# A change to a kernel

A Trainium2 kernel in raw Bass. Each change is traced through the code before it is run; then its result is given, and at the end why.

## The inputs

The reference program's inputs, by name, type and shape:

~~~text
x: float32 [2, 1024, 256]
ctx_1024: float32 [2, 77, 256]
mask_BxS2_ik0: int32 [2, 77]
g_xattn: float32 [1]
g_ffn: float32 [1]
L0_xattn_q_w: float32 [256, 256]
L0_xattn_q_b: float32 [256]
L0_xattn_k_w: float32 [256, 256]
L0_xattn_k_b: float32 [256]
L0_xattn_v_w: float32 [256, 256]
L0_xattn_v_b: float32 [256]
L0_ffn_gate_w: float32 [256, 8]
L0_ffn_w1: float32 [8, 256, 1024]
L0_ffn_w2: float32 [8, 1024, 256]
~~~

## The kernel

This version passes the check below. Parts that the changes do not touch are left out, as marked.

~~~python
from contextlib import ExitStack
import concourse.bass as bass
from concourse import mybir
F32 = mybir.dt.float32
F16 = mybir.dt.float16
BF16 = mybir.dt.bfloat16
I32 = mybir.dt.int32
ACT = mybir.ActivationFunctionType
ALU = mybir.AluOpType
AX = mybir.AxisListType
P = 128
MB = 128
# ... lines 13 to 20 left out
def flamingo_moe_block(nc, x, ctxT, mask, g_xattn, g_ffn, wqT, q_b, wkT, k_b, wvT, v_b, gate_w, w1, w2, out):
    B, L, D = x.shape
    LK = mask.shape[1]
    H, HD = 16, D // 16
    E, _, F = w1.shape
    NT = B * L // P
    TB = L // P
    KD = D // P
    KF = F // P
    HG = P // HD
    NG = H // HG
# ... lines 32 to 37 left out
    TAIL = HK - (NC - 1) * P
    VW = HD + 1
# ... lines 40 to 51 stand in the diff
    TOK = slice(D, D + 1)
    WTS = slice(D + 1, RW)
    NS = 4
    CAP = B * L + MB
    DUMP = (E - 1) * CAP + B * L
    GT = UNROLL
# ... lines 58 to 66 left out
    with ExitStack() as ctx:
        def sb(name, shape, dt):
            return ctx.enter_context(nc.sbuf_tensor(name, shape, dt))
# ... lines 70 to 73 left out
        X = sb("X", [P, NT, D], F32)
# ... lines 75 to 84 left out
        qT = sb("qT", [P, 2, 2, NG, P], F16)
        att = sb("att", [P, D], F32)
        xn2T = sb("xn2T", [P, 2, D], F32)
        wqs = sb("wqs", [P, 2, KD, D], F16)
        lent = {"probT": [probT[:, :], 0],
                "prob": [prob[:, :, :].rearrange("p a b -> p (a b)"), 0]}
        def setup_view(n, where="probT"):
            room, o = lent[where]
            lent[where][1] = o + n
            assert o + n <= room.shape[1]
            return room[:, o:o + n]
# ... lines 96 to 99 left out
        spread = setup_view(LK + P)
        maski = setup_view(B * LK).bitcast(I32).rearrange("p (b k) -> p b k", b=B)
        vb = setup_view(D, "prob")
        wq = setup_view(KD * D, "prob").rearrange("p (k n) -> p k n", k=KD)
        kTf = setup_view(NG * B * LK, "prob").rearrange("p (g n) -> p g n", g=NG)
        kTs = setup_view(NG * B * LK, "prob").bitcast(F16).rearrange("p (s g n) -> p s g n", s=2, g=NG)
# ... lines 106 to 122 stand in the diff
        hidS = setup_view(NS * 512, "spare").bitcast(F16).rearrange("p (q s n) -> p q s n", q=NS, s=2)
        xb = rows[:, 0:4, :].rearrange("p (a h) d -> p a h d", a=2)
        xbT = probT[:, 0:4 * D].bitcast(F16).rearrange("p (a n) -> p a n", a=2)
        yb = rows[:, 4:8, 0:D].rearrange("p (a h) d -> p a h d", a=2)
# ... lines 127 to 130 left out
        before = sb("before", [P, P], BF16)
# ... lines 132 to 137 left out
        qb16 = sb("qb16", [P, NG], F32)
        kb = sb("kb", [P, NG], F32)
        gains = sb("gains", [P, 4], F32)
        gffn = sb("gffn", [P, 1], F32)
        iota_i = rows[:, :, :].rearrange("p a d -> p (a d)")[:, 0:2 * NU].bitcast(I32).rearrange("p (s j) -> p s j", s=2)
# ... lines 143 to 145 left out
        rstd1 = sb("rstd1", [P, NT], F32)
        neghalf = sb("neghalf", [P, NT], F32)
# ... lines 148 to 153 stand in the diff
        mv2 = sb("mv2", [P, 2, 2], F32)
        ve2 = sb("ve2", [P, 2, 1], F32)
# ... lines 156 to 167 left out
        blk_w = sb("blk_w", [P, NU], F32)
        sloti = sb("sloti", [P, 2, 2, GT], I32)
        count = sb("count", [P, E], F32)
        desc = sb("desc", [P, E], F32)
        eoff = sb("eoff", [P, E], F32)
        kstep = sb("kstep", [P, NT], F32)
        jstep = sb("jstep", [P, NU], F32)
# ... lines 175 to 187 stand in the diff
        pT = ps("pT", [P, 512])
        pS = ps("pS", [P, 4, 512])
        pP = ps("pP", [P, 2, 512])
        pO = ps("pO", [P, 512])
        pQ = pT[:, NG * P:2 * NG * P]
# ... lines 193 to 234 left out
        q_ps = sem("q_ps")
        q_hi = sem("q_hi")
        q_lo = sem("q_lo")
# ... lines 238 to 251 left out
        xn2_ready = sem("xn2_ready")
        xbT_hi = sem("xbT_hi")
        held_made = sem("held_made")
# ... lines 255 to 260 left out
        w_lo = sem("w_lo")
        w_lo_v = sem("w_lo_v")
# ... lines 263 to 268 left out
        slots_ready = sem("slots_ready")
# ... lines 270 to 272 left out
        final_done = sem("final_done")
# ... lines 274 to 289 left out
        row_meta = sem("row_meta")
        meta_done = sem("meta_done")
# ... lines 292 to 302 left out
        def by_pool(j):
            return sum(pool_makes(n) for n in range(j + 1))
        def by_vector(j):
            return 2 * (j + 1) - by_pool(j)
        def live(t):
            return not isinstance(t, int) or 0 <= t < NT
# ... lines 309 to 314 left out
        def _(sp):
# ... lines 316 to 323 left out
            for c in range(1, 4):
                sp.dma_start(X[:, c * n:(c + 1) * n, :], xr[:, c * n:(c + 1) * n, :]).then_inc(x_in[c], 16)
# ... lines 326 to 340 left out
            for t in range(NT):
                sp.wait_ge(x1_done, t + 1)
                sp.dma_start(outr[:, t, :], X[:, t, :]).then_inc(x1_sent, 16)
            r = sp.alloc_register("row")
            def load_rows(i):
                if i > 1:
                    sp.wait_ge(xbT_ps, i - 1)
                    sp.wait_ge(meta_done, 3 * (i - 1))
                for h, n in enumerate(units[i]):
                    sp.reg_load(r, blk_r[0:1, n:n + 1])
                    sp.dma_start(xb[:, i % 2, h, :].bitcast(I32), xs[at(sp.snap(r, min_val=0, max_val=DUMP), MB), :]).then_inc(xb_in[i % 2], 16)
# ... lines 352 to 362 stand in the diff
            sp.wait_ge(blk_ready, 3)
            sp.wait_ge(rows_late, 32 * GT)
            for i in range(EP, NJ):
                load_rows(i)
            sp.wait_ge(x1_sent, 16 * NT)
            for a in range(2):
                sp.wait_ge(y_out[a], sent[NJ - 1 if (NJ - 1) % 2 == a else NJ - 2])
        @block.gpsimd
        def _(pool):
            pool.memset(ident[:, :], 0.0).then_inc(const_made, 1)
            pool.memset(ident16[:, :], 0.0).then_inc(const_made, 1)
            pool.memset(neghalf[:, :], -0.5).then_inc(const_made, 1)
# ... lines 375 to 407 left out
            pool.iota(iota_i[:, 0, :], pattern=[[MB, NU]], base=0, channel_multiplier=0).then_inc(chunk_made, 1)
            pool.iota(iota_i[:, 1, :], pattern=[[1, NU]], base=0, channel_multiplier=0).then_inc(chunk_made, 1)
            pool.wait_ge(chunk_made, nsp + 2 * NC + 3)
            pool.tensor_copy(kstep[:, :], iota_i[:, 0, 0:NT]).then_inc(chunk_made, 1)
            pool.tensor_copy(jstep[:, :], iota_i[:, 1, :]).then_inc(chunk_made, 1)
            pool.tensor_scalar(desc[:, :], iota_i[:, 1, 0:E], -1.0, float(E), ALU.mult, ALU.add).then_inc(chunk_made, 1)
            pool.tensor_scalar(eoff[:, :], iota_i[:, 1, 0:E], float(CAP), None, ALU.mult).then_inc(chunk_made, 1)
            pool.tensor_scalar(eoffd[:, :], iota_i[0:1, 1, 0:E], float(CAP), -float(DUMP), ALU.mult, ALU.add).then_inc(chunk_made, 1)
            pool.tensor_copy(estep[:, :], iota_i[0:1, 1, 0:E]).then_inc(chunk_made, 1)
            pool.tensor_copy(rstep[:, :], iota_i[0:1, 0, :]).then_inc(chunk_made, 1)
            pool.iota(tokens[:, :], pattern=[[P, NT]], base=0, channel_multiplier=1).then_inc(tokens_made, 1)
            def inverse_deviation(c):
# ... lines 420 to 423 left out
                pool.tensor_tensor(rstd1[:, q], ve1[:, q], neghalf[:, q], ALU.pow).then_inc(rstd1_done, 1)
                pool.tensor_scalar(nmean1[:, q], mv1[:, q, 0], -1.0, None, ALU.mult).then_inc(nmean1_done, 1)
                pool.wait_ge(rstd1_done, c + 1)
                pool.wait_ge(nmean1_done, c + 1)
                pool.tensor_tensor(shift1[:, q], nmean1[:, q], rstd1[:, q], ALU.mult).then_inc(shift1_done, 1)
# ... lines 429 to 431 left out
            for g in range(NG):
                for h in range(2):
                    pool.tensor_tensor(
                        kbd[:, 1, g, h, :].rearrange("p (j k) -> p j k", j=2),
# ... lines 436 to 443 stand in the diff
                pool.affine_select(out=upto[:, :, :], in_=upto[:, :, :], compare_op=ALU.is_ge, fill=0.0, base=0,
                                   pattern=[[1, E], [-1, E]], channel_multiplier=0).then_inc(zero_made, 1)
                pool.iota(zrows[:, TOK].bitcast(I32), pattern=[[0, 1]], base=B * L, channel_multiplier=1).then_inc(zero_made, 1)
            def stand_in_sent():
# ... lines 448 to 455 stand in the diff
            def deviation(s, u):
                t, a = s - 3, (u + 1) % 2
                if live(t):
                    pool.wait_ge(mv2_done, t + 1)
                    if some(t - 1):
                        pool.wait_ge(xn2_ready, t - 1)
# ... lines 462 to 470 stand in the diff
                    pool.wait_ge(row_meta, grp * 2 + 2)
                    if grp > 0:
# ... lines 473 to 484 stand in the diff
                    scatter(3, grp)
# ... lines 486 to 493 stand in the diff
                    for c in (1, 0)[:pool_makes(j)]:
                        for n in range(0, F, PIECE):
                            ins = pool.tensor_tensor(W[:, j * 2 + c, 1, n:n + PIECE], Wf[:, j * 2 + c + AHEAD, n:n + PIECE],
                                                     W[:, j * 2 + c, 0, n:n + PIECE], ALU.subtract)
                        ins.then_inc(w_lo, 1)
# ... lines 499 to 501 left out
            for i in range(NJ):
# ... lines 503 to 509 stand in the diff
                        in_=yb[:, i % 2, h, :], in_offset=None, compute_op=ALU.add).then_inc(y_out[i % 2], 16)
        @block.scalar
        def _(act):
            act.dma_start(qb[:, :], q_b).then_inc(small_in, 16)
            act.dma_start(kb[:, :], k_b).then_inc(small_in, 16)
            act.dma_start(gains[:, 0:1], g_xattn.rearrange("(o d) -> o d", o=1).broadcast_to([P, 1])).then_inc(gains_in, 16)
            act.dma_start(gains[:, 1:2], g_ffn.rearrange("(o d) -> o d", o=1).broadcast_to([P, 1])).then_inc(gains_in, 16)
            act.dma_start(maski[:, :, :], mask.rearrange("(o b) k -> o b k", o=1).broadcast_to([P, B, LK])).then_inc(mask_in, 16)
            act.dma_start(gate[:, :, :], gate_w.rearrange("(k p) e -> p k e", p=P)).then_inc(gate_in, 16)
            act.wait_ge(gains_in, 32)
            act.activation(gains[:, 2:4], gains[:, 0:2], ACT.Tanh).then_inc(tanh_done, 1)
            act.wait_ge(small_in, 32)
            act.activation(qb16[:, :], qb[:, :], ACT.Copy, scale=QSCALE).then_inc(qb_done, 1)
            act.wait_ge(wq_in, 16)
            act.activation(wqs[:, 0, :, :], wq[:, :, :], ACT.Copy, scale=QSCALE).then_inc(wq_hi, 1)
# ... lines 525 to 528 left out
            act.wait_ge(k_sb, NG)
# ... lines 530 to 538 left out
            def step(s, u, grp):
# ... lines 540 to 573 left out
                if live(j):
                    act.wait_ge(w_in[j % 2], j * 8 + 16 - j % 2 * 8)
                    if j >= AHEAD // 2:
                        act.wait_ge(w_lo, by_pool(j - AHEAD // 2))
                        if by_vector(j - AHEAD // 2) > 0:
                            act.wait_ge(w_lo_v, by_vector(j - AHEAD // 2))
                    weight_high(j, 1)
                    weight_high(j, 0)
                if grp is not None and u == 1:
                    act.wait_ge(gap_ready, grp + 1)
                    act.activation(rv["odds"][:, :], rv["gap"][:, :], ACT.Exp).then_inc(exp_ready, 1)
                t, a = s - 2, u % 2
                if live(t):
                    act.wait_ge(shift_done, t * 2 + 2)
                    act.activation(prob[:, a, :], prob[:, a, :], ACT.Exp,
                                   scale=float(HD) ** -0.5 / QSCALE).then_inc(prob_ready, 1)
                t, a = s, u % 2
                if live(t):
                    act.wait_ge(q_ps, t + 1)
                    if some(t - 1):
                        act.wait_ge(s_ps, t - 1)
                    for g in range(NG):
                        act.activation(qT[:, a, 0, g, :], pQ[:, g * P:(g + 1) * P], ACT.Identity,
                                       bias=qb16[:, g:g + 1]).then_inc(q_hi, 1)
# ... lines 598 to 600 left out
                if live(j) and pool_makes(j):
                    act.wait_ge(w_hi, j * 2 + 2)
                    for c in (1, 0)[:pool_makes(j)]:
                        last = act.activation(Wf[:, j * 2 + c + AHEAD, :], Wf[:, j * 2 + c + AHEAD, :],
# ... lines 605 to 610 stand in the diff
                    if n + 1 > NS:
                        act.wait_ge(h_lo, n + 1 - NS)
                    act.activation(hid[:, n % NS, :], hbank[n % NS][:, 0:512], ACT.Gelu_apprx_tanh,
                                   scale=1.0 / WSCALE).then_inc(h_act, 1)
            def y_copy(i):
                if i == 0:
                    act.wait_ge(rows_late, 32 * GT)
                act.wait_ge(h_used, first_step[i + 1])
# ... lines 619 to 625 stand in the diff
                n = len(units[i]) * D
                act.wait_ge(xbT_ps, i + 1)
# ... lines 628 to 640 left out
        def _(pe):
# ... lines 642 to 666 left out
            def step(s, u, grp):
# ... lines 668 to 755 left out
                if live(t):
                    b = batch_of(pe, t)
                    if isinstance(t, int) and t == 0:
                        pe.wait_ge(kbd_done, B * NG * 2)
                        pe.wait_ge(mask_done, 1)
                    pe.wait_ge(q_lo, NG * (t + 1))
# ... lines 762 to 767 left out
                    for qs, ks in ((0, 0), (0, 1), (1, 0)):
                        for g in range(NG):
                            for r in range(RG):
                                mm = pe.matmul(pS[:, r, g * PW:(g + 1) * PW], qT[r * 32:(r + 1) * 32, a, qs, g, :],
                                               kbd[r * 32:(r + 1) * 32, at(b), g, ks, :].rearrange("p o n -> p (o n)"),
                                               start=False, stop=(qs == 1 and g == NG - 1))
                    mm.then_inc(s_ps, 1)
            attention_steps(pe, step)
# ... lines 776 to 782 stand in the diff
                if i > 1:
                    pe.wait_ge(xbT_sb, i - 1)
                for h in range(len(units[i])):
                    for k in range(KD):
                        mm = pe.transpose(tbank[i % 2][:, k * w + h * P:k * w + (h + 1) * P],
# ... lines 788 to 801 stand in the diff
                    if s + 1 > NS:
                        pe.wait_ge(h_act, s + 1 - NS)
                    for m in range(per):
                        f = (s - first_step[i]) * per + m
                        for n, (k, ws, xp) in enumerate([(k, ws, xp) for k in range(KD)
# ... lines 807 to 810 left out
                    mm.then_inc(h_ps, 1)
# ... lines 812 to 818 stand in the diff
                    pe.wait_ge(h_lo, s + 1)
                    for m in range(per):
                        f = (s - first_step[i]) * per + m
                        for hp, ws in ((0, 0), (1, 0), (0, 1)):
                            for h in range(len(units[i])):
# ... lines 824 to 841 left out
        def _(dve):
# ... lines 843 to 914 left out
            def share_out(g, t0):
                R, V = rt, rv
                base = g * ROUTE
                n = SELECT
                def done(ins):
                    nonlocal n
                    n += 1
                    ins.then_inc(route_done, 1)
                def after():
                    dve.wait_ge(route_done, base + n)
                oh1 = chosen[:, 0, at(t0, GT), :]
                oh2 = chosen[:, 1, at(t0, GT), :]
                dve.wait_ge(exp_ready, g + 1)
                done(dve.tensor_scalar(V["ws"][:, :], V["odds"][:, :], 1.0, None, ALU.add))
                after()
                done(dve.reciprocal(V["rws"][:, :], V["ws"][:, :]))
                after()
                dve.tensor_scalar(comb[:, 0, :], V["rws"][:, :], gffn[:, 0:1], None, ALU.mult).then_inc(first_share, 1)
                done(dve.scalar_tensor_tensor(out=comb[:, 1, :], in0=V["odds"][:, :], scalar=gffn[:, 0:1],
                                              in1=V["rws"][:, :], op0=ALU.mult, op1=ALU.mult))
                assert n == SHARE, n
                dve.wait_ge(first_share, g + 1)
                dve.tensor_tensor(R["w1"][:, :, :], oh1, wide(comb[:, 0, :]), ALU.mult).then_inc(share_done, 1)
                after()
                dve.tensor_tensor(R["w2"][:, :, :], oh2, wide(comb[:, 1, :]), ALU.mult).then_inc(share_done, 1)
            def give_slots(g, t0):
                R = rt
                base = g * ROUTE
                n = SHARE
                oh1 = chosen[:, 0, at(t0, GT), :]
                oh2 = chosen[:, 1, at(t0, GT), :]
                def done(ins):
                    nonlocal n
                    n += 1
                    ins.then_inc(route_done, 1)
                def after():
                    dve.wait_ge(route_done, base + n)
                dve.wait_ge(rank_ps, g + 1)
                dve.wait_ge(s_ps, min(t0 + 2 * UNROLL + 1, NT))
                done(dve.tensor_tensor(R["rank"][:, :, :], pR[:, 0:GT * E].rearrange("p (t e) -> p t e", t=GT),
                                       count[:, :].rearrange("p (o e) -> p o e", o=1).broadcast_to([P, GT, E]), ALU.add))
                after()
                dve.tensor_tensor(count[:, :], pR[:, GT * E:(GT + 1) * E], count[:, :], ALU.add).then_inc(rank_used, 1)
                dve.wait_ge(rank_used, g + 1)
                done(dve.tensor_tensor(R["rank"][:, :, :], R["rank"][:, :, :],
                                       eoff[:, :].rearrange("p (o e) -> p o e", o=1).broadcast_to([P, GT, E]), ALU.add))
                after()
                done(dve.tensor_tensor(R["s1"][:, :, :], R["rank"][:, :, :], oh1, ALU.mult))
                done(dve.tensor_tensor(R["s2"][:, :, :], R["rank"][:, :, :], oh2, ALU.mult))
                after()
                done(dve.tensor_reduce(slot[:, 0, :], R["s1"][:, :, :], AX.X, ALU.add))
                done(dve.tensor_reduce(slot[:, 1, :], R["s2"][:, :, :], AX.X, ALU.add))
                rec = rows[:, g % 2 * GT:(g % 2 + 1) * GT, :]
                dve.wait_ge(share_done, g * 2 + 2)
                dve.wait_ge(tokens_made, 1)
                dve.tensor_copy(rec[:, :, TOK].bitcast(I32), tokens[:, at(t0, GT)].rearrange("p (t o) -> p t o", o=1)).then_inc(row_meta, 1)
                dve.tensor_tensor(rec[:, :, WTS], R["w1"][:, :, :], R["w2"][:, :, :], ALU.add).then_inc(row_meta, 1)
                after()
                dve.tensor_scalar(sloti[:, g % 2, :, :], slot[:, :, :], 0.0, None, ALU.add).then_inc(slots_ready, 1)
                assert n == ROUTE, n
            def block_diagonal_keys():
                dve.wait_ge(kT_lo, 1)
                dve.wait_ge(pair_made, 1)
                for g in range(NG):
                    for h in range(2):
                        dve.tensor_tensor(
                            kbd[:, 0, g, h, :].rearrange("p (j k) -> p j k", j=2),
                            kTs[:, h, g, 0:LK].rearrange("p (o k) -> p o k", o=1).broadcast_to([P, 2, LK]),
                            pairm[:, :, :].broadcast_to([P, 2, LK]), ALU.mult).then_inc(kbd_done, 1)
                dve.wait_ge(mask_in, 16)
                dve.tensor_scalar(maskrow[:, :, 0, :], maski[:, :, :],
                                  0.0, MASKED, ALU.is_gt, ALU.mult).then_inc(mask_done, 1)
# ... lines 987 to 997 left out
            def step(s, u, grp):
                t, a = s - 2, u % 2
                if live(t):
# ... lines 1001 to 1004 left out
                    dve.tensor_reduce(peak, scores, AX.X, ALU.max).then_inc(max_done, 2)
# ... lines 1006 to 1008 left out
                    def shift(r0):
                        dve.tensor_tensor(shifted[:, r0:r0 + 2, :, :], scores[:, r0:r0 + 2, :, :],
                                          peak[:, r0:r0 + 2, :].rearrange("p r (h o) -> p r h o", o=1).broadcast_to([P, 2, HR, LK]),
                                          ALU.subtract).then_inc(shift_done, 1)
                    shift(0)
                t, a = s, u % 2
                if live(t):
                    dve.wait_ge(xnT_hi, t + 1)
                    dve.tensor_tensor(xnT[:, a, 1, :, :], pT[:, 0:KD * P].rearrange("p (k n) -> p k n", k=KD),
                                      xnT[:, a, 0, :, :], ALU.subtract).then_inc(xnT_lo, 1)
# ... lines 1019 to 1022 left out
                if live(t):
                    dve.wait_ge(rstd2_done, t + 1)
                    if t >= 2 * GT:
                        dve.wait_ge(xn2T_ps, t - 2 * GT + 1)
# ... lines 1027 to 1034 stand in the diff
                    heads = pO[:, 0:H * VW].rearrange("p (h w) -> p h w", h=H)
                    dve.reciprocal(rsum[:, a, :], heads[:, :, HD]).then_inc(rsum_done, 1)
                    dve.wait_ge(rsum_done, t + 1)
                    dve.tensor_tensor(att[:, :].rearrange("p (h w) -> p h w", h=H), heads[:, :, 0:HD],
                                      rsum[:, a, :].rearrange("p (h o) -> p h o", o=1).broadcast_to([P, H, HD]),
                                      ALU.mult).then_inc(att_done, 1)
# ... lines 1041 to 1043 left out
                    dve.scalar_tensor_tensor(out=xt, in0=att[:, :], scalar=gains[:, 2:3], in1=xt,
                                             op0=ALU.mult, op1=ALU.add).then_inc(x1_done, 1)
                    n = dve.snap(t + 1)
                    dve.wait_ge(const_made, CONSTS)
                    dve.wait_ge(x1_done, n)
                    dve.bn_stats(stat2[:, a, :], xt).then_inc(stat2_done, 1)
                    n = dve.snap(t + 1)
# ... lines 1051 to 1082 stand in the diff
                return v.rearrange("p (j o) -> p j o", o=1).broadcast_to([v.shape[0], n, E])
            def by_expert(v, n):
                return v.rearrange("p (o e) -> p o e", o=1).broadcast_to([v.shape[0], n, E])
            nearly = 0
            def early_table():
                X = early
# ... lines 1089 to 1094 left out
                dve.wait_ge(w_lo, by_pool(NT - 1))
                dve.wait_ge(w_lo_v, by_vector(NT - 1))
# ... lines 1097 to 1101 left out
                made(dve.tensor_scalar(X["held"][:, :], X["full"][:, :], 2.0, None, ALU.mult))
                made(dve.tensor_tensor(cum[:, 0, :, :], by_expert(X["held"][:, :], E), upto[:, :, :], ALU.mult))
                made(dve.tensor_reduce(X["end"][:, :], cum[:, 0, :, :], AX.X, ALU.add))
                dve.memset(pastP[:, 0:EU, 0:1], 1.0).then_inc(early_made, 1)
                dve.tensor_tensor(X["prev"][:, :], X["end"][:, :], X["held"][:, :], ALU.subtract).then_inc(early_made, 1)
                made(dve.tensor_tensor(pastP[:, 0:EU, 1:], by_unit(jstep[:, 0:EU], EU), by_expert(X["end"][:, :], EU), ALU.is_ge), 3)
                dve.tensor_scalar(X["cap"][:, :], X["prev"][:, :], float(EU), None, ALU.min).then_inc(early_made, 1)
                dve.scalar_tensor_tensor(out=coef[:, 0, :], in0=X["prev"][0:1, :], scalar=-float(MB), in1=eoffd[:, :],
                                         op0=ALU.mult, op1=ALU.add).then_inc(early_made, 1)
                made(dve.tensor_tensor(owner[:, 0:EU, :], pastP[:, 0:EU, 0:E], pastP[:, 0:EU, 1:], ALU.subtract), 3)
                dve.scalar_tensor_tensor(out=X["units"][:, :], in0=X["end"][:, :], scalar=float(EU), in1=X["cap"][:, :],
                                         op0=ALU.min, op1=ALU.subtract).then_inc(early_made, 1)
                made(dve.tensor_tensor(rowP[:, 0:EU, :], by_unit(rstep[:, 0:EU], EU), by_expert(coef[:, 0, :], EU), ALU.add), 2)
                dve.tensor_tensor(named[:, 0:EU, :], owner[0:1, 0:EU, :], by_expert(estep[:, :], EU), ALU.mult).then_inc(early_made, 1)
                made(dve.tensor_tensor(rowP[:, 0:EU, :], rowP[:, 0:EU, :], owner[0:1, 0:EU, :], ALU.mult), 2)
                dve.tensor_reduce(uexp[:, 0:EU], named[:, 0:EU, :], AX.X, ALU.add).then_inc(early_made, 1)
                made(dve.tensor_reduce(urow[:, 0:EU], rowP[:, 0:EU, :], AX.X, ALU.add), 2)
                dve.tensor_scalar(blk_r[:, 0:EU], urow[:, 0:EU], float(DUMP), None, ALU.add).then_inc(early_ready, 1)
                dve.tensor_reduce(blk_e[:, 0:EP], uexp[:, 0:EU].rearrange("p (j o) -> p j o", o=2), AX.X, ALU.max).then_inc(early_ready, 1)
                made(dve.scalar_tensor_tensor(out=eoffx[:, :], in0=X["units"][0:1, :], scalar=float(MB), in1=eoffd[:, :],
                                              op0=ALU.mult, op1=ALU.add))
            attention_steps(dve, step)
            nfin = 1
            def fin(ins, n=1):
                nonlocal nfin
                nfin += n
                ins.then_inc(final_done, 1)
                dve.wait_ge(final_done, nfin)
            def blkdone(ins):
                ins.then_inc(blk_ready, 1)
            def full_table():
                nonlocal nfin
# ... lines 1134 to 1174 stand in the diff
                dve.wait_ge(xbT_hi, i + 1)
                dve.tensor_tensor(xbT[:, i % 2, KD * w:2 * KD * w], tbank[i % 2][:, 0:KD * w], xbT[:, i % 2, 0:KD * w],
# ... lines 1177 to 1185 stand in the diff
                    if s + 1 > NS:
                        dve.wait_ge(h_used, s + 1 - NS)
                    n = s % NS
# ... lines 1189 to 1202 stand in the diff
    from concourse.bass_utils import run_bass_kernel_spmd as run
# ... lines 1204 to 1230 left out
~~~

## The check

Each version is built for the chip and then run in the instruction-level simulator with its race detector on. The run must end, and the outputs must be finite and agree with the reference within bounds. A version can fail by a data race, a semaphore race, a deadlock, NaN or inf, wrong values, a read of memory that it has not written, or a refusal by the build. The simulator fills memory that was never written with NaN and refuses most reads of bytes that still belong to an earlier tile.

## Change 1, to the kernel above

~~~diff
--- before.py
+++ after.py
@@ -40,12 +40,13 @@
     CH = 3
     head0 = [min(P * c // LK, H - CH) for c in range(NC)]
     NP = B * L * 2 // (2 * MB)
-    NU = 2 * NP + E - 1
-    NJ = NP + E - 1
+    NU = 2 * NP + E
+    NJ = NP + E
     EP = 3
     EU = 2 * EP
-    units = [[2 * i, 2 * i + 1] if i < NP else [NP + i] for i in range(NJ)]
-    first_unit = [u[0] for u in units] + [NU]
+    jobs = list(range(NJ))
+    units = [[2 * n, 2 * n + 1] if n < NP else [NP + n] for n in jobs]
+    first_unit = [sum(len(u) for u in units[:i]) for i in range(NJ + 1)]
     first_step = [KF * MB // 512 * u for u in first_unit]
     sent = [MB // P * sum(len(units[n]) for n in range(i % 2, i + 1, 2)) * 16 for i in range(NJ)]
     RW = D + 1 + E
@@ -106,17 +107,16 @@
         spare = Wf[:, WCH:WCH + AHEAD, :].rearrange("p n f -> p (n f)")
         lent["spare"] = [spare, 0]
         over = xn[:, :, :].rearrange("p a d -> p (a d)")[:, NU * E:NU * E + E * NT].rearrange("p (e k) -> p e k", e=E)
-        cum = setup_view(2 * E * E, "spare").rearrange("p (s e k) -> p s e k", s=2, e=E)
-        pastP = setup_view(NU * (E + 1), "spare").rearrange("p (j e) -> p j e", j=NU)
-        pastS = setup_view(E * (E + 1), "spare").rearrange("p (j e) -> p j e", j=E)
-        owner = setup_view(NU * E, "spare").rearrange("p (j e) -> p j e", j=NU)
-        ownerS = setup_view(E * E, "spare").rearrange("p (j e) -> p j e", j=E)
-        rowP = setup_view(NU * E, "spare")[0:1, :].rearrange("p (j e) -> p j e", j=NU)
-        rowS = setup_view(E * E, "spare")[0:1, :].rearrange("p (j e) -> p j e", j=E)
-        named = setup_view(NU * E, "spare")[0:1, :].rearrange("p (j e) -> p j e", j=NU)
-        zrows = setup_view(RW, "spare")
+        cum = setup_view(E * E, "spare").rearrange("p (s e k) -> p s e k", s=1, e=E)
+        NB = 2 * NP
+        pastP = setup_view(NB * (E + 1), "spare").rearrange("p (j e) -> p j e", j=NB)
+        owner = setup_view(NB * E, "spare").rearrange("p (j e) -> p j e", j=NB)
+        rowP = setup_view(NB * E, "spare")[0:1, :].rearrange("p (j e) -> p j e", j=NB)
+        named = setup_view(NB * E, "spare")[0:1, :].rearrange("p (j e) -> p j e", j=NB)
+        lent["wqs"] = [wqs[:, :, :, :].rearrange("p s k n -> p (s k n)").bitcast(F32), 0]
+        zrows = setup_view(RW, "wqs")
         weighed = xn[:, :, :].rearrange("p a d -> p (a d)")[:, 0:NU * E].rearrange("p (j e) -> p j e", j=NU)
-        upto = setup_view(E * E, "spare").rearrange("p (e k) -> p e k", e=E)
+        upto = setup_view(E * E, "wqs").rearrange("p (e k) -> p e k", e=E)
         uexp, urow, srow = (probT[0:1, 4 * D + o:4 * D + o + n]
                             for o, n in ((0, NU), (NU, NU), (2 * NU, E)))
         hid = lent["prob"][0][:, 0:NS * 512].rearrange("p (q n) -> p q n", q=NS)
@@ -148,6 +148,7 @@
         nmean1 = sb("nmean1", [P, NT], F32)
         shift1 = sb("shift1", [P, NT], F32)
         held = sb("held", [P, 1], F32)
+        idle = sb("idle", [P, 1], F32)
         mx = sb("mx", [P, 2, H], F32)
         rsum = sb("rsum", [P, 2, H], F32)
         stat2 = sb("stat2", [P, 2, 6], F32)
@@ -175,13 +176,13 @@
         rstep = sb("rstep", [1, NU], F32)
         nblk = sb("nblk", [P, 2, E], F32)
         held_by = sb("held_by", [P, 2, E], F32)
-        end = sb("end", [P, 2, E], F32)
+        end = sb("end", [P, E], F32)
         estep = sb("estep", [1, E], F32)
         eoffd = sb("eoffd", [1, E], F32)
         eoffx = sb("eoffx", [1, E], F32)
         early = {n: sb("early_" + n, [P, E], F32) for n in ("full", "held", "end", "prev", "cap", "units")}
         coef = sb("coef", [1, 2, E], F32)
-        blk_e = sb("blk_e", [1, NJ], I32)
+        blk_e = sb("blk_e", [1, NP], I32)
         blk_r = sb("blk_r", [1, NU], I32)
         padrow = sb("padrow", [1, E], F32)
         padi = sb("padi", [1, E], I32)
@@ -352,11 +353,14 @@
             sp.wait_ge(early_ready, 1)
             for k in range(GT):
                 sp.wait_ge(rows_sent[k], 32 * (NT // GT - 1))
-            for i in range(EP):
-                load_rows(i)
+            load_rows(0)
+            load_rows(1)
             sp.wait_ge(blk_ready, 1)
             sp.wait_ge(dump_sent, 32)
             for e in range(E):
+                if e == E // 2:
+                    for i in range(2, EP):
+                        load_rows(i)
                 sp.reg_load(r, padi[0:1, e:e + 1])
                 sp.dma_start(xs[at(sp.snap(r, min_val=0, max_val=(E - 1) * CAP + B * L), MB), :], zrows.bitcast(I32)).then_inc(pads_sent, 16)
             sp.wait_ge(pads_sent, 16 * E)
@@ -436,8 +440,7 @@
                         kTs[:, h, g, LK:2 * LK].rearrange("p (o k) -> p o k", o=1).broadcast_to([P, 2, LK]),
                         pairm[:, :, :].broadcast_to([P, 2, LK]), ALU.mult).then_inc(kbd_done, 1)
             def stand_in_rows():
-                pool.wait_ge(w_lo, by_pool(NT - 1))
-                pool.wait_ge(w_lo_v, by_vector(NT - 1))
+                pool.wait_ge(q_ps, NT)
                 pool.memset(zrows, 0.0).then_inc(zero_made, 1)
                 pool.memset(upto[:, :, :], 1.0).then_inc(zero_made, 1)
                 pool.wait_ge(zero_made, 2)
@@ -448,8 +451,8 @@
                 pool.wait_ge(zero_made, 4)
                 pool.dma_start(xs[DUMP:DUMP + MB, :], zrows.bitcast(I32)).then_inc(dump_sent, 16)
                 pool.dma_start(out[B * L:B * L + P, :], zrows[:, 0:D]).then_inc(dump_sent, 16)
-            def scatter(k, g):
-                for c in range(2):
+            def scatter(k, g, ways=(0, 1)):
+                for c in ways:
                     pool.indirect_dma_start(
                         out=xs[:, :], out_offset=bass.IndirectOffsetOnAxis(ap=sloti[:, g % 2, c, k:k + 1], axis=0),
                         in_=rows[:, g % 2 * GT + k, :].bitcast(I32), in_offset=None).then_inc(rows_late if g == NT // GT - 1 else rows_sent[k], 16)
@@ -462,9 +465,27 @@
                     pool.tensor_scalar(ve2[:, a, :], mv2[:, a, 1:2], EPS, None, ALU.add).then_inc(ve2_done, 1)
                     pool.wait_ge(ve2_done, t + 1)
                     pool.tensor_tensor(rstd2[:, a, :], ve2[:, a, :], neghalf[:, 0:1], ALU.pow).then_inc(rstd2_done, 1)
+            def scatter_while_last_tile(s, u, grp):
+                pool.wait_ge(xn2_ready, NT - 2)
+                pool.wait_ge(slots_ready, grp + 1)
+                pool.wait_ge(row_meta, grp * 2 + 2)
+                pool.wait_ge(held_made, grp)
+                pool.tensor_tensor(held[:, :], neghalf[:, 0:1], neghalf[:, 0:1], ALU.mult).then_inc(held_made, 1)
+                scatter(0, grp)
+                scatter(1, grp)
+                pool.wait_ge(xn2_ready, NT - 1)
+                scatter(2, grp, (0,))
+                deviation(s, u)
+                scatter(2, grp, (1,))
+                pool.wait_ge(xn2_ready, NT)
+                scatter(3, grp)
             def step(s, u, grp):
+                if s == NT + 1:
+                    stand_in_rows()
+                    stand_in_sent()
                 if s == NT + 2:
-                    stand_in_rows()
+                    scatter_while_last_tile(s, u, grp)
+                    return
                 if grp is not None and u == 2:
                     pool.wait_ge(xn2_ready, min(s - GT, NT))
                     pool.wait_ge(slots_ready, grp + 1)
@@ -473,12 +494,8 @@
                         pool.wait_ge(held_made, grp)
                     pool.tensor_tensor(held[:, :], neghalf[:, 0:1], neghalf[:, 0:1], ALU.mult).then_inc(held_made, 1)
                     scatter(0, grp)
-                    if s == NT + 2:
-                        deviation(s, u)
                     scatter(1, grp)
-                    if s == NT + 2:
-                        stand_in_sent()
-                if grp is not None and u == 3:
+                if grp is not None and u == 3 and s != NT + 3:
                     pool.wait_ge(xn2_ready, min(s - GT, NT))
                     scatter(2, grp)
                     pool.wait_ge(xn2_ready, min(s - GT + 1, NT))
@@ -486,8 +503,7 @@
                 if s == 1:
                     for c in range(1, 4):
                         inverse_deviation(c)
-                if s != NT + 2:
-                    deviation(s, u)
+                deviation(s, u)
                 j = s - WS
                 if live(j) and pool_makes(j):
                     pool.wait_ge(w_scaled, j + 1)
@@ -503,7 +519,7 @@
                 pool.wait_ge(meta_done, 3 * (i + 1))
                 if i > 0:
                     pool.wait_ge(y_out[(i - 1) % 2], sent[i - 1])
-                for h, n in enumerate(units[i]):
+                for h, n in enumerate(range(first_unit[i], first_unit[i + 1])):
                     pool.wait_ge(y_sb, n + 1)
                     pool.indirect_dma_start(
                         out=out[:, :], out_offset=bass.IndirectOffsetOnAxis(ap=blk_tok[:, n:n + 1], axis=0),
@@ -605,6 +621,7 @@
                                               ACT.Copy, scale=WSCALE)
                     last.then_inc(w_scaled, 1)
             attention_steps(act, step)
+            act.activation(idle[:, :], gains[:, 0:1], ACT.Gelu_apprx_tanh)
             def gelu(i):
                 for n in range(first_step[i], first_step[i + 1]):
                     act.wait_ge(h_ps, n + 1)
@@ -619,7 +636,7 @@
                 act.wait_ge(meta_done, 3 * (i + 1))
                 if i > 1:
                     act.wait_ge(y_out[i % 2], sent[i - 2])
-                for h, n in enumerate(units[i]):
+                for h, n in enumerate(range(first_unit[i], first_unit[i + 1])):
                     act.activation(yb[:, i % 2, h, :], ybank[i % 2][:, h * D:(h + 1) * D], ACT.Copy,
                                    scale=blk_w[:, n:n + 1]).then_inc(y_sb, 1)
             def x_high(i):
@@ -776,7 +793,8 @@
             pe.wait_ge(early_ready, 2)
             pe.wait_ge(w_lo, by_pool(NT - 1))
             pe.wait_ge(w_lo_v, by_vector(NT - 1))
-            ereg = pe.alloc_register("block_expert")
+            ereg = [pe.alloc_register(f"block_expert{a}") for a in range(2)]
+            expert = {}
             def load_x(i):
                 w = len(units[i]) * P
                 pe.wait_ge(xb_in[i % 2], sent[i])
@@ -788,14 +806,17 @@
                                           xb[:, i % 2, h, k * P:(k + 1) * P], ident[:, :])
                 mm.then_inc(xbT_ps, 1)
             def expert_of(i):
-                if i == EP:
+                k = jobs[i]
+                if k >= NP:
+                    return k - NP
+                if k == EP:
                     pe.wait_ge(blk_ready, 3)
-                pe.reg_load(ereg, blk_e[0:1, i:i + 1])
-                return pe.snap(ereg, min_val=0, max_val=E - 1)
+                pe.reg_load(ereg[k % 2], blk_e[0:1, k:k + 1])
+                return pe.snap(ereg[k % 2], min_val=0, max_val=E - 1)
             def up(i):
                 w = len(units[i]) * P
                 per = 512 // w
-                e = expert_of(i)
+                e = expert[i] = expert_of(i)
                 xT = xbT[:, i % 2, 0:2 * KD * w].rearrange("p (s k n) -> p s k n", s=2, k=KD)
                 pe.wait_ge(xbT_sb, i + 1)
                 for s in range(first_step[i], first_step[i + 1]):
@@ -812,7 +833,7 @@
             def down(i):
                 w = len(units[i]) * P
                 per = 512 // w
-                e = expert_of(i)
+                e = expert[i]
                 if i > 1:
                     pe.wait_ge(y_sb, first_unit[i - 1])
                 for s in range(first_step[i], first_step[i + 1]):
@@ -1027,8 +1048,6 @@
                         dve.wait_ge(rows_sent[t % GT], 32 * (t // GT - 1))
                     dve.tensor_scalar(rows[:, r, 0:D], X[:, at(t), :].rearrange("p o d -> p (o d)"), mv2[:, a, 0:1],
                                       rstd2[:, a, :], ALU.subtract, ALU.mult).then_inc(xn2_ready, 1)
-                if s == NT + 3:
-                    early_table()
                 t, a = s - 3, (u + 1) % 2
                 if live(t):
                     dve.wait_ge(o_ps, t + 1)
@@ -1051,32 +1070,37 @@
                     dve.wait_ge(const_made, CONSTS)
                     dve.wait_ge(stat2_done, n)
                     dve.bn_aggr(mv2[:, a, :], stat2[:, a, :]).then_inc(mv2_done, 1)
+                if isinstance(s, int) and s == 0:
+                    block_diagonal_keys()
+                t, a = s, u % 2
+                if live(t):
+                    dve.wait_ge(q_hi, NG * (t + 1))
+                    for g in range(NG):
+                        dve.scalar_tensor_tensor(out=qT[:, a, 1, g, :], in0=pQ[:, g * P:(g + 1) * P],
+                                                 scalar=qb16[:, g:g + 1], in1=qT[:, a, 0, g, :],
+                                                 op0=ALU.add, op1=ALU.subtract).then_inc(q_lo, 1)
                 t = s - 5
                 if live(t):
                     dve.wait_ge(logit_ps, t + 1)
                     dve.tensor_copy(logit[:, t, :], pO[:, LO:LO + E]).then_inc(logit_sb, 1)
+                if s == NT + 3:
+                    early_table()
+                if s == NT + 1:
+                    share_out(grp, grp * GT)
+                    give_slots(grp, grp * GT)
                 j = s - WS
                 if live(j):
                     dve.wait_ge(w_hi, j * 2 + 2)
                     for c in (1, 0)[pool_makes(j):]:
                         dve.scalar_tensor_tensor(out=W[:, j * 2 + c, 1, :], in0=Wf[:, j * 2 + c + AHEAD, :], scalar=WSCALE,
                                                  in1=W[:, j * 2 + c, 0, :], op0=ALU.mult, op1=ALU.subtract).then_inc(w_lo_v, 1)
-                if isinstance(s, int) and s == 0:
-                    block_diagonal_keys()
-                t, a = s, u % 2
-                if live(t):
-                    dve.wait_ge(q_hi, NG * (t + 1))
-                    for g in range(NG):
-                        dve.scalar_tensor_tensor(out=qT[:, a, 1, g, :], in0=pQ[:, g * P:(g + 1) * P],
-                                                 scalar=qb16[:, g:g + 1], in1=qT[:, a, 0, g, :],
-                                                 op0=ALU.add, op1=ALU.subtract).then_inc(q_lo, 1)
                 if isinstance(s, int) and s == 1:
                     block_diagonal_values()
                     for c in range(1, 4):
                         statistics(c)
                 if grp is not None and u == 0:
                     select_experts(grp, grp * GT)
-                if grp is not None and u == 1:
+                if grp is not None and u == 1 and s != NT + 1:
                     share_out(grp, grp * GT)
                     give_slots(grp, grp * GT)
             def by_unit(v, n):
@@ -1134,41 +1158,31 @@
                 fin(dve.tensor_tensor(over[:, :, :], count[:, :].rearrange("p (e o) -> p e o", o=1).broadcast_to([P, E, NT]),
                                       kstep[:, :].rearrange("p (o k) -> p o k", o=1).broadcast_to([P, E, NT]), ALU.is_gt))
                 dve.tensor_tensor(padrow[:, :], count[0:1, :], eoff[0:1, :], ALU.add).then_inc(max_done, 1)
+                dve.tensor_reduce(nblk[:, 1, :], over[:, :, :], AX.X, ALU.add).then_inc(final_done, 1)
+                fin(dve.tensor_reduce(nblk[:, 0, :], over[:, :, :].rearrange("p e (k o) -> p e k o", o=2)[:, :, :, 1], AX.X, ALU.add), 2)
                 dve.wait_ge(max_done, 2 * NT + 1)
                 blkdone(dve.tensor_copy(padi[:, :], padrow[:, :]))
-                fin(dve.tensor_reduce(nblk[:, 1, :], over[:, :, :], AX.X, ALU.add), 1)
-                fin(dve.tensor_reduce(nblk[:, 0, :], over[:, :, :].rearrange("p e (k o) -> p e k o", o=2)[:, :, :, 1], AX.X, ALU.add))
-                dve.scalar_tensor_tensor(out=held_by[:, 0, :], in0=nblk[:, 0, :], scalar=2.0, in1=early["units"][:, :],
-                                         op0=ALU.mult, op1=ALU.subtract).then_inc(final_done, 1)
-                fin(dve.scalar_tensor_tensor(out=held_by[:, 1, :], in0=nblk[:, 0, :], scalar=-2.0, in1=nblk[:, 1, :],
-                                             op0=ALU.mult, op1=ALU.add), 2)
-                fin(dve.tensor_tensor(cum[:, :, :, :], held_by[:, :, :].rearrange("p s (o e) -> p s o e", o=1).broadcast_to([P, 2, E, E]),
-                                      upto[:, :, :].rearrange("p (o e) k -> p o e k", o=1).broadcast_to([P, 2, E, E]), ALU.mult))
-                fin(dve.tensor_reduce(end[:, :, :], cum[:, :, :, :], AX.X, ALU.add))
+                fin(dve.scalar_tensor_tensor(out=held_by[:, 0, :], in0=nblk[:, 0, :], scalar=2.0, in1=early["units"][:, :],
+                                             op0=ALU.mult, op1=ALU.subtract))
+                dve.scalar_tensor_tensor(out=held_by[:, 1, :], in0=nblk[:, 0, :], scalar=-2.0, in1=nblk[:, 1, :],
+                                         op0=ALU.mult, op1=ALU.add).then_inc(final_done, 1)
+                fin(dve.tensor_tensor(cum[:, 0, :, :], by_expert(held_by[:, 0, :], E), upto[:, :, :], ALU.mult), 2)
+                dve.scalar_tensor_tensor(out=coef[:, 1, :], in0=nblk[0:1, 0, :], scalar=2.0 * MB, in1=eoffd[:, :],
+                                         op0=ALU.mult, op1=ALU.add).then_inc(final_done, 1)
+                fin(dve.tensor_reduce(end[:, :], cum[:, 0, :, :], AX.X, ALU.add), 2)
                 dve.memset(pastP[:, EU:, 0:1], 1.0).then_inc(final_done, 1)
-                dve.memset(pastS[:, :, 0:1], 1.0).then_inc(final_done, 1)
-                dve.tensor_tensor(pastP[:, EU:, 1:], by_unit(jstep[:, 0:NU - EU], NU - EU), by_expert(end[:, 0, :], NU - EU), ALU.is_ge).then_inc(final_done, 1)
-                dve.tensor_tensor(pastS[:, :, 1:], by_unit(desc[:, :], E), by_expert(end[:, 1, :], E), ALU.is_gt).then_inc(final_done, 1)
-                fin(dve.scalar_tensor_tensor(out=coef[:, 1, :], in0=held_by[0:1, 0, :], scalar=float(MB), in1=eoffx[:, :],
-                                             op0=ALU.mult, op1=ALU.add), 5)
-                dve.scalar_tensor_tensor(out=coef[:, 0, :], in0=end[0:1, 0, :], scalar=-float(MB), in1=coef[:, 1, :],
+                dve.tensor_tensor(urow[:, NB:], coef[:, 1, :], held_by[0:1, 1, :], ALU.mult).then_inc(final_done, 1)
+                dve.scalar_tensor_tensor(out=coef[:, 0, :], in0=end[0:1, :], scalar=-float(MB), in1=coef[:, 1, :],
                                          op0=ALU.mult, op1=ALU.add).then_inc(final_done, 1)
-                dve.tensor_tensor(owner[:, EU:, :], pastP[:, EU:, 0:E], pastP[:, EU:, 1:], ALU.subtract).then_inc(final_done, 1)
-                fin(dve.tensor_tensor(ownerS[:, :, :], pastS[:, :, 0:E], pastS[:, :, 1:], ALU.subtract), 3)
-                dve.tensor_tensor(rowP[:, EU:, :], by_unit(rstep[:, 0:NU - EU], NU - EU), by_expert(coef[:, 0, :], NU - EU), ALU.add).then_inc(final_done, 1)
-                fin(dve.tensor_tensor(rowS[:, :, :], ownerS[0:1, :, :], by_expert(coef[:, 1, :], E), ALU.mult), 2)
+                fin(dve.tensor_tensor(pastP[:, EU:, 1:], by_unit(jstep[:, 0:NB - EU], NB - EU), by_expert(end[:, :], NB - EU), ALU.is_ge), 4)
+                dve.tensor_tensor(rowP[:, EU:, :], by_unit(rstep[:, 0:NB - EU], NB - EU), by_expert(coef[:, 0, :], NB - EU), ALU.add).then_inc(final_done, 1)
+                fin(dve.tensor_tensor(owner[:, EU:, :], pastP[:, EU:, 0:E], pastP[:, EU:, 1:], ALU.subtract), 2)
                 dve.tensor_tensor(rowP[:, EU:, :], rowP[:, EU:, :], owner[0:1, EU:, :], ALU.mult).then_inc(final_done, 1)
-                fin(dve.tensor_reduce(srow, rowS[:, :, :], AX.X, ALU.add), 2)
-                dve.tensor_tensor(owner[:, NU - E:, :], owner[:, NU - E:, :], ownerS[:, :, :], ALU.add).then_inc(final_done, 1)
-                fin(dve.tensor_reduce(urow[:, EU:], rowP[:, EU:, :], AX.X, ALU.add), 2)
-                dve.tensor_tensor(named[:, EU:, :], owner[0:1, EU:, :], by_expert(estep[:, :], NU - EU), ALU.mult).then_inc(final_done, 1)
-                fin(dve.tensor_tensor(urow[:, NU - E:], urow[:, NU - E:], srow, ALU.add), 2)
+                fin(dve.tensor_tensor(named[:, EU:, :], owner[0:1, EU:, :], by_expert(estep[:, :], NB - EU), ALU.mult), 2)
+                dve.tensor_reduce(urow[:, EU:NB], rowP[:, EU:, :], AX.X, ALU.add).then_inc(final_done, 1)
+                fin(dve.tensor_reduce(uexp[:, EU:NB], named[:, EU:, :], AX.X, ALU.add), 2)
                 blkdone(dve.tensor_scalar(blk_r[:, EU:], urow[:, EU:], float(DUMP), None, ALU.add))
-                fin(dve.tensor_reduce(uexp[:, EU:], named[:, EU:, :], AX.X, ALU.add))
-                dve.tensor_copy(blk_e[:, NP:NJ], uexp[:, 2 * NP:NU]).then_inc(final_done, 1)
-                blkdone(dve.tensor_reduce(blk_e[:, EP:NP], uexp[:, EU:2 * NP].rearrange("p (j o) -> p j o", o=2), AX.X, ALU.max))
-                nfin += 1
-                dve.wait_ge(final_done, nfin)
+                blkdone(dve.tensor_reduce(blk_e[:, EP:NP], uexp[:, EU:NB].rearrange("p (j o) -> p j o", o=2), AX.X, ALU.max))
             def xb_copy(i):
                 c = len(units[i])
                 n, w = first_unit[i], c * P
@@ -1177,9 +1191,14 @@
                                   ALU.subtract).then_inc(xbT_sb, 1)
                 rec = xb[:, i % 2, 0:c, :]
                 dve.tensor_copy(blk_tok[:, n:n + c].rearrange("p (h o) -> p h o", o=1), rec[:, :, TOK].bitcast(I32)).then_inc(meta_done, 1)
-                dve.tensor_tensor(weighed[:, n:n + c, :], rec[:, :, WTS], owner[:, n:n + c, :], ALU.mult).then_inc(meta_done, 1)
-                dve.wait_ge(meta_done, 3 * i + 2)
-                dve.tensor_reduce(blk_w[:, n:n + c], weighed[:, n:n + c, :], AX.X, ALU.add).then_inc(meta_done, 1)
+                if c == 1:
+                    e = D + 1 + jobs[i] - NP
+                    dve.tensor_copy(blk_w[:, n:n + 1], rec[:, 0, e:e + 1]).then_inc(meta_done, 2)
+                else:
+                    b = units[i][0]
+                    dve.tensor_tensor(weighed[:, b:b + c, :], rec[:, :, WTS], owner[:, b:b + c, :], ALU.mult).then_inc(meta_done, 1)
+                    dve.wait_ge(meta_done, 3 * i + 2)
+                    dve.tensor_reduce(blk_w[:, n:n + c], weighed[:, b:b + c, :], AX.X, ALU.add).then_inc(meta_done, 1)
             def split(i):
                 for s in range(first_step[i], first_step[i + 1]):
                     dve.wait_ge(h_act, s + 1)
@@ -1189,14 +1208,13 @@
                     dve.tensor_copy(hidS[:, n, 0, :], hid[:, n, :]).then_inc(h_hi, 1)
                     dve.wait_ge(h_hi, s + 1)
                     dve.tensor_tensor(hidS[:, n, 1, :], hid[:, n, :], hidS[:, n, 0, :], ALU.subtract).then_inc(h_lo, 1)
+            full_table()
             xb_copy(0)
             xb_copy(1)
             for i in range(NJ):
                 if i > 0 and i + 1 < NJ:
                     xb_copy(i + 1)
                 split(i)
-                if i == 0:
-                    full_table()
 def kernel(**inputs):
     import numpy as np
     import concourse.bacc as bacc
~~~

### Trace

1. The diff, in order.
   - Job tables: `NU`, `NJ` grow by one; `units`, `first_unit` come from `jobs`.
   - Views: `cum` has one layer, the S views go, P views shrink to `NB`; `zrows`, `upto` move from `spare` to `wqs`.
   - `idle` is new; `end` and `blk_e` shrink.
   - SP: `load_rows(2)` moves into the pad loop.
   - Pool: `stand_in_rows` moves to NT+1 with another wait; `scatter_while_last_tile` handles NT+2 and returns.
   - ACT: an unsignalled Gelu into `idle`.
   - PE: two `ereg`; fixed experts for single jobs.
   - DVE: `early_table`, the q split, the logit copy and the last-but-one group's share-out change place; `full_table` is rewritten and runs before `xb_copy(0)`; single jobs get another weight copy.

2. Sizes. The two halves of `pT` make 2*NG*P = 512, so NG = 2, D = 256, KD = 2. NT and E come from the input shapes: NT = 16, E = 8. Then NP = 16, NB = 32, NU = 40, NJ = 24. Job 15 is [30, 31], job 16 is [32], job 23 is [39]. `first_unit` ends at 16*2 + 8 = 40. `urow[:, NB:]` has 8 columns, matching `coef` and `held_by`. `blk_e[:, EP:NP]` has 13, matching (32-6)/2.

3. Does `wqs` hold the moved views? It has 2*2*256 = 1024 fp16, or 512 fp32. `zrows` takes 265 and `upto` 64, total 329. The views in `spare` shrink. Both new views are written by Pool under those names before `zero_made` reaches four.

4. Can Pool overwrite `wqs` while PE reads it? The new wait is `pool.wait_ge(q_ps, NT)`, and `act.wait_ge(q_ps, t + 1)` shows that `q_ps` rises once per finished q tile. NT means all projections are complete. The old `w_lo` waits protected `spare`, which Pool no longer writes here; `early_table` keeps its own waits at `w_lo` and `w_lo_v` before writing `cum`. The memset, then the TOK iota, stay ordered by `zero_made` 2, and the DMAs by 4. Closed.

5. Does the `return` at NT+2 lose a `w_lo` increment? The old Pool began that very step with `wait_ge(w_lo, by_pool(NT - 1))`, and Pool is the producer. All its low halves were therefore made by NT+1, so the skipped block had nothing live that Pool makes. No increment is lost.

6. Does `scatter_while_last_tile` cycle with DVE? For NT = 16, s = 18: `xn2_ready` 14, `slots_ready`, `row_meta` and `held_made` belong to DVE step 17 or earlier Pool work. `xn2_ready` 15 comes at the top of DVE step 18 and needs `rstd2_done` 15, made by Pool at 17. Next `deviation` waits for `mv2_done` 16, made later in DVE step 18. The last wait, 16, comes in DVE step 19 after `rstd2_done` 16, already made. The row-slot waits there need only older groups, as `32 * (t // GT - 1)` gives. Step NT+3 skips scatter 2 and 3, so each `rows_sent` still gets 32 per group. The final group at NT+6 and NT+7 takes the ordinary path.

7. DVE reorder. `early_table` waits for `by_vector(NT - 1)` before the W block of NT+3. Could DVE owe that increment to itself? It stood before the W block in the old step as well, and the old wait needed the increments from previous steps; the block has not moved to a later step. At NT+1 the share-out now precedes W, and the q split precedes the logit copy. ACT waits for `by_vector(j - AHEAD // 2)` before its Exp and q work; that asks for an older job. The assignments of ACT's `j` and PE's waits on `logit_sb` are left out, so these two orders cannot be fully closed; no printed line makes a cycle or an unguarded PSUM read.

8. `full_table`, run by hand. `over` fins; the two reductions count 2; `held_by` 0 counts 1; `held_by` 1 with `cum` 2; `coef` 1 with `end` 2. Then memset, single `urow`, `coef` 0 and `pastP` count 4; `rowP` with `owner` 2; the product with `named` 2; `urow` with `uexp` 2. Every reader follows the wait covering its operand, which matters since the Trainium skill's VectorE page says the DRAIN does not make a same-engine read-after-write safe. `blk_r` and `blk_e` follow the last wait. `blk_ready` still rises three times, `padi` first. `max_done` is 2NT+1.

9. Are the values right? With count 300: `nblk` 1 = 3, `nblk` 0 = 1, remainder 1; single row = 256 + e*CAP. With count 512 the remainder is 0, so the row is DUMP, with zero weights and token rows past B*L. A pair's row is MB*(j-end) + 2*MB*`nblk` 0 + offset, equal to the old sum through `eoffx`. Pairs likely total at most 16, and `NB` holds 32 units. Early units are even, so a pair has one expert.

10. Does early `full_table` block anything? It begins directly with `over` and waits on no SP, PE or ACT job. Its `count` was waited for through `rank_used`. `over` starts at 320 in xn, past `weighed`. The initial `final_done` increment is in left-out lines.

11. SP: `load_rows(2)` needs `xbT_ps` 1 and `meta_done` 3. Jobs 0 and 1 are already loaded; DVE reaches `xb_copy(0)` after publishing `padi`, needing no pad. PE needs no `blk_ready` before job 3. Early units lie below count and pads start at count, so the overlapping transfers are disjoint.

12. `xb_copy` for a single: 1 + 2 = 3 increments, as waiters at `3 * (i + 1)` expect. Column D+1+(job-NP) is the expert's weight written through `WTS`. Pair jobs read `owner` only below 32.

13. PE registers: job i's parity register lasts until job i+2 loads; `up` saves the snapped value for `down`. The loop order is left out, though the two-job buffers suggest a lead of one. ACT's `idle` Gelu reads `gains[:, 0:1]`, loaded under `gains_in` 32; nobody else uses `idle`.

14. Weighing: the riskiest new access is Pool's write of `zrows` and `upto` over `wqs`, closed by `pool.wait_ge(q_ps, NT)`. The residual risk is the hidden PE and ACT order around the moved q split and share-out. The printed lines predict a complete run with matching values.

Verdict before the run: it passes the check (chance of passing: 77 in 100).

### Result

The version passed the check. It also gave the right result on a Trainium2 chip.

## Why change 1 passed

A near version failed with a semaphore race:

~~~text
SemaphoreRace: Pool (I-926) increments semaphore 177:rows_sent2 from 64 to 80 and is not ordered after DVE (I-11385)'s wait for it >= 64, which can be met by Pool (I-862) (incremented it to 48), Pool (I-865) (incremented it to 64) and also by Pool (I-865) (incremented it to 64) and this update: on hardware the wait may pass after either.
~~~

From that version to this one:

~~~diff
--- before.py
+++ after.py
@@ -467,5 +467,5 @@
                     pool.tensor_tensor(rstd2[:, a, :], ve2[:, a, :], neghalf[:, 0:1], ALU.pow).then_inc(rstd2_done, 1)
             def scatter_while_last_tile(s, u, grp):
-                pool.wait_ge(xn2_ready, (grp + 1) * GT)
+                pool.wait_ge(xn2_ready, NT - 2)
                 pool.wait_ge(slots_ready, grp + 1)
                 pool.wait_ge(row_meta, grp * 2 + 2)
@@ -474,7 +474,9 @@
                 scatter(0, grp)
                 scatter(1, grp)
+                pool.wait_ge(xn2_ready, NT - 1)
                 scatter(2, grp, (0,))
                 deviation(s, u)
                 scatter(2, grp, (1,))
+                pool.wait_ge(xn2_ready, NT)
                 scatter(3, grp)
             def step(s, u, grp):
~~~

The easiest place to break is moving group 2's third scatter from step NT+3 into step NT+2, beside DVE's counted wait on the same semaphore.

The message's 64 in `32 * (t // GT - 1)` on `rows_sent2` fits tile 14, with NT 16 and GT 4. Group 1's two copies take the count to 48 and 64 (I-862, I-865). Group 2's first copy takes it to 80 (I-926). The near version waited only for `(grp + 1) * GT`, which is 12, so I-926 was not ordered after tile 14's wait.

The rule is in the message and on the Trainium skill's DMA page: each of 16 engines posts its own +1, so with two DMAs in flight a later one's early increments can fill a count before the earlier has landed. DVE could then overwrite a row still being sent. Harm on a chip was not run for the near version.

Here `pool.wait_ge(xn2_ready, NT - 1)` precedes `scatter(2, grp, (0,))`. The fifteenth `xn2_ready` comes from the write DVE makes after tile 14's wait. In the same way `NT - 2` orders scatters 0 and 1 after the waits of tiles 12 and 13, and `NT` orders scatter 3 after tile 15's. The kernel before had the same guards as `min(s - GT, NT)` and `min(s - GT + 1, NT)`: 14, 15 and 16.

The trace in hindsight. The forecast was right. Step 6 came nearest: it placed `xn2_ready` 14, 15 and 16 in DVE steps 17, 18 and 19, correctly, but used them only to exclude a cycle. It never asked whether group 2's increments could meet DVE's wait for 64, so the reason for the three thresholds is missing. Step 4 closed the `wqs` reuse soundly. Steps 8 and 12 recount correctly. Step 7 left the q split and share-out order open, step 10 the first `final_done` increment, and step 13 the PE loop order, all on left-out lines; the passing run and the right chip result settle these for this version. NT = 16 comes from the input shapes in step 2, and the message's counts agree with it.

To carry over. When a DMA that increments a reused semaphore is issued earlier, check that each new increment is ordered after every consumer's wait for the previous count or after the increments which that wait counted, one slot at a time, as well as checking for a cycle.
